# A change to a kernel

A Trainium2 kernel in Tile for eight cores. Each change is traced through the code before it is run; then its result is given, and at the end why.

## The inputs

From the reference program:

~~~python
kernel_name = 'mk_macaron_d1_jaxref_r8_179046'
~~~

The reference program's inputs, by name, type and shape, before any split over the cores:

~~~text
L0_attn_x: bfloat16 [8, 512, 128]
L0_attn_W_qkv: bfloat16 [128, 384]
L0_attn_b_qkv: bfloat16 [384]
L0_attn_W_out: bfloat16 [128, 128]
L0_attn_b_out: bfloat16 [128]
L0_ffn_gate_w: bfloat16 [64, 128]
L0_ffn_gate_b: bfloat16 [64]
L0_ffn_w1: bfloat16 [64, 88, 128]
L0_ffn_w2: bfloat16 [64, 128, 88]
L0_ffn_w3: bfloat16 [64, 88, 128]
L0_ffn_ws1: bfloat16 [176, 128]
L0_ffn_ws2: bfloat16 [128, 176]
L0_ffn_ws3: bfloat16 [176, 128]
~~~

## The kernel

This version passes the check below. Lines that stand in the diff are not repeated here, as marked.

~~~python
import numpy as np
import ml_dtypes
from concourse import mybir, bass, masks
AF = mybir.ActivationFunctionType
ALU = mybir.AluOpType
AX = mybir.AxisListType
BF = mybir.dt.bfloat16
F16 = mybir.dt.float16
F32 = mybir.dt.float32
I16 = mybir.dt.int16
U16 = mybir.dt.uint16
ALLC = ("core_a", "core_b", "hbm")
GROUPS = [list(range(8))]
def input_shard_spec():
    return {
        "L0_attn_x": (ALLC, None, None),
        "L0_ffn_w1": (ALLC, None, None),
        "L0_ffn_w2": (ALLC, None, None),
        "L0_ffn_w3": (ALLC, None, None),
    }
def _consts():
    p = np.arange(128)[:, None]
    m = np.arange(128)[None, :]
    c256 = np.arange(256)[None, :]
    bf = {}
    bf["ident"] = (p == m) * 1.0
    bf["lt"] = (p < m) * 1.0 - 1024.0 * (p == m)
    for b in range(2):
        q = p + 128 * b
        bf["pfx%d" % b] = ((q % 8) == (c256 % 8)) * (q // 8 < c256 // 8) * 1.0
# ... lines 31 to 50 stand in the diff
            w = a.shape[1]
            off[k] = (o, w)
            arrs.append(a)
            pad = (-w) % 4
            if pad:
# ... lines 56 to 65 stand in the diff
        tc.tile_pool(name="wk", bufs=2) as wk,
        tc.tile_pool(name="sm", bufs=4) as sm,
        tc.tile_pool(name="ps", bufs=1, space=bass.MemoryType.PSUM) as psp,
# ... lines 69 to 89 stand in the diff
        def CH(k):
            o, w = o16[k]
            return ch_t[:, o:o + w]
# ... lines 93 to 188 stand in the diff
            mx = sm.tile([128, 4], F32, name="mx")
            nc.vector.tensor_reduce(mx[:], lg[:], axis=AX.X, op=ALU.max)
# ... lines 191 to 196 stand in the diff
            nc.vector.reciprocal(rsm[:], sums[:])
            sel = wk.tile([128, 4, 64], F32, name="sel")
            m8 = sm.tile([128, 4, 8], F32, name="m8")
            msend = wk.tile([128, 8, 4, 8], BF, name="msend")
            wsend = wk.tile([128, 8, 4, 8], BF, name="wsend")
            for j in range(4):
                nc.vector.scalar_tensor_tensor(sel[:, j, :], ex[:, j, :], rsm[:, j:j + 1], gbb[:], op0=ALU.mult, op1=ALU.add)
                nc.vector.max(m8[:, j, :], sel[:, j, :])
                nc.vector.tensor_scalar(msend[:, :, j, :], sel[:, j, :].rearrange("p (s e) -> p s e", s=8), m8[:, j, 5:6], None, op0=ALU.is_ge)
            mrx = wk.tile([128, 256], BF, name="mrx")
            exchange("m", mrx[:].rearrange("p (r f) -> p r f", r=8), msend[:].rearrange("p s j e -> p s (j e)"), "R p S f -> S p R f", "rearrange")
            rq = sm.tile([128, 4], F32, name="rq")
            nc.vector.tensor_scalar(rq[:], rsm[:], 0.25, None, op0=ALU.mult)
            for j in range(4):
# ... lines 211 to 230 stand in the diff
            nc.vector.tensor_scalar(hi[:], P[:], 0x7FF0, None, op0=ALU.bitwise_and)
            LO = wk.tile([128, 32, 16, 8], BF, name="LO")
# ... lines 233 to 246 stand in the diff
            nc.tensor.matmul(ixp[:], lhsT=CH("sel1"), rhs=dm[:].rearrange("p h e -> p e h"), start=True, stop=True)
            idx = wk.tile([128, 33], U16, name="idx")
            nc.vector.memset(idx[:, 32:33], 0)
# ... lines 250 to 375 stand in the diff
                nc.tensor.matmul(stp[:, c, :], lhsT=kt[:, cp, :], rhs=v1[:, cp, :, :], start=(cp == 0), stop=(cp == c))
# ... lines 377 to 418 stand in the diff
~~~

## The check

Each version is built for the chip and then run in the instruction-level simulator with its race detector on. The run must end, and the outputs must be finite and agree with the reference within bounds. A version can fail by a data race, a semaphore race, a deadlock, NaN or inf, wrong values, a read of memory that it has not written, or a refusal by the build. The simulator fills memory that was never written with NaN and refuses most reads of bytes that still belong to an earlier tile. Tile gives a tile its slot at its first write; tiles of one tag take their slots in the order in which the code first writes them, while other ready work may be reordered; a deadlock over slots is found when the kernel is built. The race detector takes semaphore waits and drains, with what follows from them, as order. Queue order serves between TensorE's matmuls and transposes, except in the row-tile case below; on another engine it does not order a compute instruction's write after an earlier compute instruction's read, whatever the distance. It also counts as data races, when nothing orders them, two engines on one PSUM bank and 32-partition quadrant, reads included; two matmuls from different row tiles of one tiling mode into one bank and quadrant; and two Pool instructions in which different Q7 cores both read or both write the same 16 partitions, the cores being counted from each operand's start partition. A wait on an engine's compute instruction covers its earlier compute instructions. Most reads of SBUF or PSUM bytes last written under another tensor's name are refused, padding included.

## Change 1, to the kernel above

~~~diff
--- before.py
+++ after.py
@@ -31,20 +31,20 @@
     bf["cmask"] = (p <= m) * 1.0
     bf["negm"] = (p > m) * -1.0e30
     bf["blk"] = (p // 8 == np.arange(144)[None, :] // 9) * 1.0
-    bf["g8"] = (p // 16 == np.arange(8)[None, :]) * 1.0
     he = np.arange(32)[None, :]
     bf["diag"] = (p % 8 == he % 8) * 1.0
-    c512 = np.arange(512)[None, :]
-    bf["dl"] = ((p % 8 == c512 // 64) & (p // 8 == c512 % 16)) * 1.0
     bf["ones"] = np.ones((128, 128))
     h16 = {}
     h16["v"] = (c256 // 8) * 128 + p - 2048.0
     h16["sel1"] = (p // 8 == m % 16) * 1.0
-    h16["sel2"] = (p % 16 == m % 16) * 1.0
+    h16["ident16"] = (p == m) * 1.0
     f = {}
-    f["bc"] = np.broadcast_to(4097.0 - (c256 // 32) * 512 - (c256 % 8) * 64, (128, 256))
     f["rm"] = ((p // 8) % 4 == np.arange(4)[None, :]) * 1.0
-    f["mhalf"] = np.full((128, 4), -0.5)
+    chh = np.arange(32)[None, :]
+    f["m2"] = (((chh // 2) % 4 == (p % 64) // 16) & (chh % 2 == p // 64)) * 1.0
+    f["rb"] = 1.0 - ((p % 64) - 32.0) ** 2
+    y = np.arange(4096)[None, :]
+    ca = ((p % 64) == y // 64) * np.where(p < 64, 2.0 * ((y % 64) - 32.0), -1.0)
     def pack(d, dt):
         off, o, arrs = {}, 0, []
         for k, a in d.items():
@@ -56,10 +56,10 @@
                 arrs.append(np.zeros((128, pad)))
             o += w + pad
         return np.ascontiguousarray(np.concatenate(arrs, 1)).astype(dt), off
-    return pack(bf, ml_dtypes.bfloat16), pack(h16, np.float16), pack(f, np.float32)
+    return pack(bf, ml_dtypes.bfloat16), pack(h16, np.float16), pack(f, np.float32), np.ascontiguousarray(ca).astype(np.float16)
 def kernel(tc, ins, outs):
     nc = tc.nc
-    (abf, obf), (a16, o16), (af, of) = _consts()
+    (abf, obf), (a16, o16), (af, of), aca = _consts()
     s_q = 8.0 ** -0.5
     with (
         tc.tile_pool(name="cst", bufs=1) as cst,
@@ -69,21 +69,26 @@
     ):
         cnt = [0]
         def ps(tag, shape, dt=F32):
-            n = {"a": 3, "b": 3, "o": 2}[tag]
+            n = {"c": 3, "b": 1, "o": 1}[tag]
             cnt[0] += 1
             return psp.tile(shape, dt, tag=tag, bufs=n, name="ps%d" % cnt[0])
+        warm = cst.tile([128, 1], F32, name="warm")
+        nc.vector.memset(warm[:], 0.0)
+        nc.scalar.activation(warm[:], warm[:], AF.Tanh)
         x0 = cst.tile([128, 4, 128], BF, name="x0")
-        nc.sync.dma_start(out=x0[:], in_=ins["L0_attn_x"][:, :, :].rearrange("o (j p) d -> p (o j) d", p=128))
-        cf_t = cst.tile([128, af.shape[1]], F32, name="cf_t")
-        nc.scalar.dma_start(out=cf_t[:], in_=nc.inline_tensor(af, name="cst_f32")[:, :])
+        xv = ins["L0_attn_x"][:, :, :].rearrange("o (j p) d -> p (o j) d", p=128)
+        nc.sync.dma_start(out=x0[:, 0:2, :], in_=xv[:, 0:2, :])
+        nc.scalar.dma_start(out=x0[:, 2:4, :], in_=xv[:, 2:4, :])
         gw = cst.tile([64, 128], BF, name="gw")
         nc.scalar.dma_start(out=gw[:], in_=ins["L0_ffn_gate_w"][:, :])
+        cb_t = cst.tile([128, abf.shape[1]], BF, name="cb_t")
+        nc.sync.dma_start(out=cb_t[:], in_=nc.inline_tensor(abf, name="cst_bf16")[:, :])
         gbb = cst.tile([128, 64], BF, name="gbb")
         nc.scalar.dma_start(out=gbb[:], in_=ins["L0_ffn_gate_b"][:].unsqueeze(0).broadcast_to([128, 64]))
-        cb_t = cst.tile([128, abf.shape[1]], BF, name="cb_t")
-        nc.sync.dma_start(out=cb_t[:], in_=nc.inline_tensor(abf, name="cst_bf16")[:, :])
+        cf_t = cst.tile([128, af.shape[1]], F32, name="cf_t")
+        nc.sync.dma_start(out=cf_t[:], in_=nc.inline_tensor(af, name="cst_f32")[:, :])
         ch_t = cst.tile([128, a16.shape[1]], F16, name="ch_t")
-        nc.scalar.dma_start(out=ch_t[:], in_=nc.inline_tensor(a16, name="cst_f16")[:, :])
+        nc.sync.dma_start(out=ch_t[:], in_=nc.inline_tensor(a16, name="cst_f16")[:, :])
         def CB(k):
             o, w = obf[k]
             return cb_t[:, o:o + w]
@@ -93,96 +98,97 @@
         def CF(k):
             o, w = of[k]
             return cf_t[:, o:o + w]
+        ws1n = cst.tile([88, 2, 128], BF, name="ws1n")
+        nc.sync.dma_start(out=ws1n[:], in_=ins["L0_ffn_ws1"][:, :].rearrange("(s i) d -> i s d", i=88))
+        ws3n = cst.tile([88, 2, 128], BF, name="ws3n")
+        nc.sync.dma_start(out=ws3n[:], in_=ins["L0_ffn_ws3"][:, :].rearrange("(s i) d -> i s d", i=88))
+        ws2n = cst.tile([128, 176], BF, name="ws2n")
+        nc.sync.dma_start(out=ws2n[:], in_=ins["L0_ffn_ws2"][:, :])
         w1n = cst.tile([88, 8, 128], BF, name="w1n")
         nc.sync.dma_start(out=w1n[:], in_=ins["L0_ffn_w1"][:, :, :].rearrange("e i d -> i e d"))
         w3n = cst.tile([88, 8, 128], BF, name="w3n")
-        nc.scalar.dma_start(out=w3n[:], in_=ins["L0_ffn_w3"][:, :, :].rearrange("e i d -> i e d"))
+        nc.sync.dma_start(out=w3n[:], in_=ins["L0_ffn_w3"][:, :, :].rearrange("e i d -> i e d"))
         w2n = cst.tile([128, 8, 88], BF, name="w2n")
         nc.sync.dma_start(out=w2n[:], in_=ins["L0_ffn_w2"][:, :, :].rearrange("e d i -> d e i"))
-        ws1n = cst.tile([88, 2, 128], BF, name="ws1n")
-        nc.scalar.dma_start(out=ws1n[:], in_=ins["L0_ffn_ws1"][:, :].rearrange("(s i) d -> i s d", i=88))
-        ws3n = cst.tile([88, 2, 128], BF, name="ws3n")
-        nc.sync.dma_start(out=ws3n[:], in_=ins["L0_ffn_ws3"][:, :].rearrange("(s i) d -> i s d", i=88))
-        ws2n = cst.tile([128, 176], BF, name="ws2n")
-        nc.scalar.dma_start(out=ws2n[:], in_=ins["L0_ffn_ws2"][:, :])
+        ca_t = cst.tile([128, 4096], F16, name="ca_t")
+        nc.sync.dma_start(out=ca_t[:], in_=nc.inline_tensor(aca, name="cst_ca")[:, :])
         wqkv = cst.tile([128, 384], BF, name="wqkv")
         nc.sync.dma_start(out=wqkv[:], in_=ins["L0_attn_W_qkv"][:, :])
         wo = cst.tile([128, 128], BF, name="wo")
-        nc.scalar.dma_start(out=wo[:], in_=ins["L0_attn_W_out"][:, :])
+        nc.sync.dma_start(out=wo[:], in_=ins["L0_attn_W_out"][:, :])
         bq = cst.tile([128, 2], BF, name="bq")
         nc.sync.dma_start(out=bq[:], in_=ins["L0_attn_b_qkv"][0:256].rearrange("(s p) -> p s", p=128), allow_slow_non_contiguous=True)
-        brow = cst.tile([1, 384], BF, name="brow")
-        nc.scalar.dma_start(out=brow[:, 0:256], in_=ins["L0_attn_b_qkv"][128:384].unsqueeze(0))
-        nc.scalar.dma_start(out=brow[:, 256:384], in_=ins["L0_attn_b_out"][:].unsqueeze(0))
+        brow = cst.tile([1, 256], BF, name="brow")
+        nc.sync.dma_start(out=brow[:, 0:128], in_=ins["L0_attn_b_qkv"][256:384].unsqueeze(0))
+        nc.sync.dma_start(out=brow[:, 128:256], in_=ins["L0_attn_b_out"][:].unsqueeze(0))
         idf = cst.tile([128, 128], F32, name="idf")
         masks.make_identity(nc, idf[:])
         identb = CB("ident")
+        v1 = cst.tile([128, 4, 16, 9], BF, name="v1")
+        nc.gpsimd.memset(v1[:], 1.0)
         xbig = cst.tile([128, 3 * 4096], BF, name="xbig")
-        ybig = cst.tile([128, 3 * 4096 + 64], BF, name="ybig")
-        nc.gpsimd.memset(ybig[:, 8192:8256], 0.0)
         xall = xbig[:, 4096:8192]
-        yall = ybig[:, 4096:8192 + 1]
+        yall = cst.tile([128, 8, 4, 128], BF, name="yall")
+        Amat = cst.tile([128, 32, 512], BF, name="Amat")
         gwT = cst.tile([128, 64], F32, name="gwT")
-        t = ps("a", [128, 64], BF)
-        nc.tensor.transpose(t[:], gw[:], identb[0:64, 0:64])
-        nc.scalar.copy(gwT[:], t[:])
         bqs = cst.tile([128, 6], F32, name="bqs")
-        def prep_ffn_weights():
-            w1T = cst.tile([128, 8, 88], BF, name="w1T")
-            w3T = cst.tile([128, 8, 88], BF, name="w3T")
-            w2T = cst.tile([88, 8, 128], BF, name="w2T")
-            for src, dst in ((w1n, w1T), (w3n, w3T)):
-                t = ps("b", [128, 8, 88], BF)
-                for e in range(8):
-                    nc.tensor.transpose(t[:, e, :], src[:, e, :], identb[0:88, 0:88])
-                nc.scalar.copy(dst[:], t[:])
-            t = ps("b", [88, 8, 128], BF)
-            for e in range(8):
-                nc.tensor.transpose(t[:, e, :], w2n[:, e, :], identb)
-            nc.scalar.copy(w2T[:], t[:])
+        epsf = 1e-4
+        wts = {}
+        def prep_shared():
             ws1T = cst.tile([128, 2, 88], BF, name="ws1T")
             ws3T = cst.tile([128, 2, 88], BF, name="ws3T")
             ws2T = cst.tile([88, 2, 128], BF, name="ws2T")
-            t = ps("b", [128, 4, 88], BF)
+            t = ps("c", [128, 4, 88], BF)
             for s in range(2):
                 nc.tensor.transpose(t[:, s, :], ws1n[:, s, :], identb[0:88, 0:88])
                 nc.tensor.transpose(t[:, 2 + s, :], ws3n[:, s, :], identb[0:88, 0:88])
             nc.scalar.copy(ws1T[:], t[:, 0:2, :])
             nc.scalar.copy(ws3T[:], t[:, 2:4, :])
-            t = ps("b", [88, 2, 128], BF)
+            t = ps("c", [88, 2, 128], BF)
             for s in range(2):
                 nc.tensor.transpose(t[:, s, :], ws2n[:, s * 88:(s + 1) * 88], identb)
             nc.scalar.mul(ws2T[:], t[:], 0.25)
-            return w1T, w3T, w2T, ws1T, ws3T, ws2T
-        def layernorm(xj, out_ap):
-            st = sm.tile([128, 6], F32, name="st")
-            mv = sm.tile([128, 2], F32, name="mv")
-            ve = sm.tile([128, 1], F32, name="ve")
-            rs = sm.tile([128, 1], F32, name="rs")
-            nc.vector.bn_stats(st[:], xj)
-            nc.vector.bn_aggr(mv[:], st[:])
-            nc.gpsimd.tensor_scalar(ve[:], mv[:, 1:2], 1e-5, None, op0=ALU.add)
-            nc.gpsimd.tensor_tensor(rs[:], ve[:], CF("mhalf")[:, 0:1], op=ALU.pow)
-            nc.vector.tensor_scalar(out_ap, xj, mv[:, 0:1], rs[:, 0:1], op0=ALU.subtract, op1=ALU.mult)
-        wts = [None]
+            wts["s"] = (ws1T, ws3T, ws2T)
+        def prep_experts():
+            w1T = cst.tile([128, 8, 88], BF, name="w1T")
+            w3T = cst.tile([128, 8, 88], BF, name="w3T")
+            w2T = cst.tile([88, 8, 128], BF, name="w2T")
+            for src, dst in ((w1n, w1T), (w3n, w3T)):
+                t = ps("c", [128, 8, 88], BF)
+                for e in range(8):
+                    nc.tensor.transpose(t[:, e, :], src[:, e, :], identb[0:88, 0:88])
+                nc.scalar.copy(dst[:], t[:])
+            t = ps("c", [88, 8, 128], BF)
+            for e in range(8):
+                nc.tensor.transpose(t[:, e, :], w2n[:, e, :], identb)
+            nc.scalar.copy(w2T[:], t[:])
+            wts["e"] = (w1T, w3T, w2T)
+            nc.vector.tensor_scalar(bqs[:, 0:1], bq[:, 0:1], s_q, float(-np.log(s_q)), op0=ALU.mult, op1=ALU.add)
+            nc.vector.tensor_scalar(bqs[:, 1:2], bq[:, 0:1], epsf / s_q, None, op0=ALU.add)
+            nc.vector.tensor_copy(bqs[:, 2:3], bq[:, 1:2])
+            nc.vector.tensor_scalar(bqs[:, 3:4], bq[:, 1:2], epsf, None, op0=ALU.add)
+        def layernorm(xs, outs_):
+            n = len(xs)
+            mv = sm.tile([128, n, 2], F32, name="mv%d" % n)
+            rs = sm.tile([128, n], F32, name="rs%d" % n)
+            for i in range(n):
+                st = sm.tile([128, 6], F32, name="st")
+                nc.vector.bn_stats(st[:], xs[i])
+                nc.vector.bn_aggr(mv[:, i, :], st[:])
+            nc.gpsimd.tensor_scalar(rs[:], mv[:, :, 1], 1e-5, -0.5, op0=ALU.add, op1=ALU.pow)
+            for i in range(n):
+                nc.vector.tensor_scalar(outs_[i], xs[i], mv[:, i, 0:1], rs[:, i:i + 1], op0=ALU.subtract, op1=ALU.mult)
         def exchange(tag, out_ap, in_ap, pat, kind):
             with tc.collective(replica_groups=GROUPS, shared_outs=[out_ap], sems=1, stream=tag) as cc:
                 (recv,) = cc.sems
                 inc = cc.remote_dma_broadcast_einops(out_ap, in_ap, remote_sem=recv, **{kind: pat})
                 cc.wait_inc(recv, inc, acquire=[out_ap])
-        def ffn(xin, xout, emit):
-            xn = wk.tile([128, 4, 128], F32, name="xn")
-            xT32 = wk.tile([128, 512], F32, name="xT32")
-            xTb = wk.tile([128, 512], BF, name="xTb")
-            tp = ps("a", [128, 512])
-            for j in range(4):
-                layernorm(xin[:, j, :], xn[:, j, :])
-                nc.tensor.transpose(tp[:, j * 128:(j + 1) * 128], xn[:, j, :], idf[:])
-            for j in range(2):
-                sl = slice(j * 256, j * 256 + 256)
-                nc.vector.tensor_copy(xT32[:, sl], tp[:, sl])
-                nc.scalar.copy(xTb[:, sl], tp[:, sl])
+        def ffn(xin, xTb, xT32, xout, emit, post):
             exchange("big", xall.rearrange("p (r f) -> p r f", r=8), xTb[:], "R p f -> S p R f", "repeat")
+            if "s" not in wts:
+                t = ps("b", [128, 64], BF)
+                nc.tensor.transpose(t[:], gw[:], identb[0:64, 0:64])
+                nc.vector.tensor_copy(gwT[:], t[:])
             lg = ps("b", [128, 4, 64])
             for j in range(4):
                 nc.tensor.matmul(lg[:, j, :], lhsT=xT32[:, j * 128:(j + 1) * 128], rhs=gwT[:], start=True, stop=True)
@@ -191,6 +197,9 @@
             ex = wk.tile([128, 4, 64], F32, name="ex")
             nc.vector.tensor_tensor(ex[:], lg[:], mx[:].unsqueeze(2).broadcast_to([128, 4, 64]), op=ALU.subtract)
             nc.scalar.activation(ex[:], ex[:], AF.Exp)
+            if "s" not in wts:
+                prep_shared()
+            ws1T, ws3T, ws2T = wts["s"]
             sums = sm.tile([128, 4], F32, name="sums")
             nc.vector.tensor_reduce(sums[:], ex[:], axis=AX.X, op=ALU.add)
             rsm = sm.tile([128, 4], F32, name="rsm")
@@ -211,20 +220,34 @@
                 nc.vector.scalar_tensor_tensor(wsend[:, :, j, :], ex[:, j, :].rearrange("p (s e) -> p s e", s=8), rq[:, j:j + 1], msend[:, :, j, :], op0=ALU.mult, op1=ALU.mult)
             wrx = wk.tile([128, 256], BF, name="wrx")
             exchange("w", wrx[:].rearrange("p (r f) -> p r f", r=8), wsend[:].rearrange("p s j e -> p s (j e)"), "R p S f -> S p R f", "rearrange")
-            if wts[0] is None:
-                wts[0] = prep_ffn_weights()
-            w1T, w3T, w2T, ws1T, ws3T, ws2T = wts[0]
-            tt = ps("b", [128, 2])
+            hs = wk.tile([88, 2, 512], BF, name="hs")
+            def shared(s):
+                AB = ps("c", [88, 2, 512])
+                nc.tensor.matmul(AB[:, 0, :], lhsT=ws1T[:, s, :], rhs=xTb[:], start=True, stop=True)
+                nc.tensor.matmul(AB[:, 1, :], lhsT=ws3T[:, s, :], rhs=xTb[:], start=True, stop=True)
+                th = wk.tile([88, 512], BF, name="ths")
+                nc.scalar.activation(th[:], AB[:, 0, :], AF.Tanh, scale=0.5)
+                nc.vector.scalar_tensor_tensor(th[:], th[:], 1.0, AB[:, 0, :], op0=ALU.add, op1=ALU.mult)
+                nc.vector.tensor_tensor(hs[:, s, :], th[:], AB[:, 1, :], op=ALU.mult)
+            shared(0)
+            if "e" not in wts:
+                prep_experts()
+            w1T, w3T, w2T = wts["e"]
+            pt = ps("b", [128, 260])
+            pos, tt = pt[:, 0:256], pt[:, 256:258]
             for b in range(2):
                 nc.tensor.matmul(tt[:, b:b + 1], lhsT=mrx[:, b * 128:(b + 1) * 128], rhs=CB("ones")[:, 0:1], start=True, stop=True)
             tot = sm.tile([128, 2], BF, name="tot")
-            nc.vector.tensor_copy(tot[:], tt[:])
-            pos = ps("b", [128, 256])
-            nc.tensor.matmul(pos[:], lhsT=CB("lt"), rhs=mrx[:], start=True, stop=False)
+            nc.vector.tensor_copy(tot[:], tt)
+            nc.tensor.matmul(pos, lhsT=CB("lt"), rhs=mrx[:], start=True, stop=False)
             for b in range(2):
-                nc.tensor.matmul(pos[:], lhsT=tot[:, b:b + 1].broadcast_to([128, 128]), rhs=CB("pfx%d" % b), start=False, stop=(b == 1))
+                nc.tensor.matmul(pos, lhsT=tot[:, b:b + 1].broadcast_to([128, 128]), rhs=CB("pfx%d" % b), start=False, stop=(b == 1))
             P = wk.tile([128, 256], I16, name="P")
-            nc.vector.tensor_scalar(P[:], pos[:], 1024.0, None, op0=ALU.add)
+            nc.vector.tensor_scalar(P[:], pos, 1024.0, None, op0=ALU.add)
+            us = wk.tile([128, 256], BF, name="us")
+            nc.gpsimd.tensor_scalar(us[:], P[:], -32, 32, op0=ALU.add, op1=ALU.min)
+            urx = wk.tile([128, 256], BF, name="urx")
+            exchange("v", urx[:].rearrange("p (r f) -> p r f", r=8), us[:].rearrange("p (s f) -> p s f", s=8), "R p S f -> S p R f", "rearrange")
             lo = wk.tile([128, 256], I16, name="lo")
             hi = wk.tile([128, 256], I16, name="hi")
             nc.vector.tensor_scalar(lo[:], P[:], 15, None, op0=ALU.bitwise_and)
@@ -233,14 +256,16 @@
             HI = wk.tile([128, 4, 256], BF, name="HI")
             HV = wk.tile([128, 4, 256], F16, name="HV")
             HW = wk.tile([128, 4, 256], BF, name="HW")
+            for l in range(16):
+                nc.vector.tensor_scalar(LO[:, :, l, :], lo[:].rearrange("p (t e) -> p t e", e=8), float(l), None, op0=ALU.is_equal)
             for h in range(4):
                 nc.vector.tensor_scalar(HI[:, h, :], hi[:], float(16 * h), None, op0=ALU.is_equal)
-            nc.vector.tensor_tensor(HV[:], HI[:], CH("v").unsqueeze(1).broadcast_to([128, 4, 256]), op=ALU.mult)
-            for l in range(16):
-                nc.vector.tensor_scalar(LO[:, :, l, :], lo[:].rearrange("p (t e) -> p t e", e=8), float(l), None, op0=ALU.is_equal)
             tk = ps("b", [128, 32])
-            for T in range(32):
-                nc.tensor.matmul(tk[:], lhsT=LO[:, T, :, :].rearrange("p l e -> p (l e)"), rhs=HV[:, :, T * 8:(T + 1) * 8], start=(T == 0), stop=(T == 31))
+            for b in range(2):
+                bs = slice(b * 128, b * 128 + 128)
+                nc.vector.tensor_tensor(HV[:, :, bs], HI[:, :, bs], CH("v")[:, bs].unsqueeze(1).broadcast_to([128, 4, 128]), op=ALU.mult)
+                for T in range(b * 16, b * 16 + 16):
+                    nc.tensor.matmul(tk[:], lhsT=LO[:, T, :, :].rearrange("p l e -> p (l e)"), rhs=HV[:, :, T * 8:(T + 1) * 8], start=(T == 0), stop=(T == 31))
             dm = wk.tile([128, 4, 8], F16, name="dm")
             nc.vector.tensor_tensor(dm[:].rearrange("p h e -> p (h e)"), tk[:], CB("diag"), op=ALU.mult)
             ixp = ps("b", [128, 8, 4])
@@ -250,126 +275,132 @@
             nc.vector.tensor_scalar(idx[:, 0:32], ixp[:].rearrange("p e h -> p (e h)"), 2048.0, None, op0=ALU.add)
             xg = wk.tile([128, 516], BF, name="xg")
             nc.gpsimd.indirect_copy(xg[:], xall, idx[:], i_know_this_is_slow=True)
-            A = ps("a", [88, 512])
-            B = ps("a", [88, 512])
+            U = wk.tile([128, 4, 2, 64], F16, name="U")
+            uv = urx[:].rearrange("p (s j e) -> p j s e", s=8, j=4)
+            nc.scalar.copy(U[:, :, 0, :].rearrange("p j (s e) -> p j s e", s=8), uv)
+            nc.scalar.activation(U[:, :, 1, :].rearrange("p j (s e) -> p j s e", s=8), uv, AF.Square)
+            vt = ps("c", [128, 512], F16)
+            for j in range(4):
+                nc.tensor.transpose(vt[:, j * 128:(j + 1) * 128], U[:, j, :, :].rearrange("p a e -> p (a e)"), CH("ident16"))
+            VR = wk.tile([128, 512], F16, name="VR")
+            nc.scalar.copy(VR[:], vt[:])
+            def build(k, on_act):
+                t = ps("c", [128, 2, 512])
+                for i in range(2):
+                    q = 2 * k + i
+                    nc.tensor.matmul(t[:, i, :], lhsT=ca_t[:, q * 128:(q + 1) * 128], rhs=VR[:], start=True, stop=True)
+                if on_act:
+                    nc.scalar.activation(Amat[:, 2 * k:2 * k + 2, :], t[:], AF.Relu, bias=CF("rb")[:, 0:1])
+                else:
+                    nc.vector.tensor_scalar(Amat[:, 2 * k:2 * k + 2, :], t[:], CF("rb")[:, 0:1], 0.0, op0=ALU.add, op1=ALU.max)
+            nc.vector.tensor_tensor(HW[:], HI[:], wrx[:].unsqueeze(1).broadcast_to([128, 4, 256]), op=ALU.mult)
+            wq = ps("b", [128, 32])
+            for T in range(32):
+                nc.tensor.matmul(wq[:], lhsT=LO[:, T, :, :].rearrange("p l e -> p (l e)"), rhs=HW[:, :, T * 8:(T + 1) * 8], start=(T == 0), stop=(T == 31))
+            dw = wk.tile([128, 32], F16, name="dw")
+            nc.vector.tensor_tensor(dw[:], wq[:], CB("diag"), op=ALU.mult)
+            build(0, True)
+            wsp = ps("b", [128, 32])
+            nc.tensor.matmul(wsp[:], lhsT=CH("sel1"), rhs=dw[:], start=True, stop=True)
+            wm = wk.tile([128, 4, 4, 2], F32, name="wm")
+            nc.vector.tensor_tensor(wm[:], wsp[:].rearrange("p (h c g) -> p c h g", h=4, c=4), CF("m2").rearrange("p (c h g) -> p c h g", c=4, h=4), op=ALU.mult)
+            W = sm.tile([128, 4], F32, name="W")
+            nc.vector.tensor_reduce(W[:], wm[:].rearrange("p c h g -> p c (h g)"), axis=AX.X, op=ALU.add)
+            for k in range(1, 6):
+                build(k, k % 2 == 0)
+            shared(1)
+            AB = ps("c", [88, 2, 512])
             for e in range(8):
                 sl = slice(e * 64, e * 64 + 64)
-                nc.tensor.matmul(A[:, sl], lhsT=w1T[:, e, :], rhs=xg[:, sl], start=True, stop=True)
-                nc.tensor.matmul(B[:, sl], lhsT=w3T[:, e, :], rhs=xg[:, sl], start=True, stop=True)
+                nc.tensor.matmul(AB[:, 0, sl], lhsT=w1T[:, e, :], rhs=xg[:, sl], start=True, stop=True)
+                nc.tensor.matmul(AB[:, 1, sl], lhsT=w3T[:, e, :], rhs=xg[:, sl], start=True, stop=True)
             th = wk.tile([88, 512], BF, name="th")
             hh = wk.tile([88, 512], BF, name="hh")
+            Y = ps("b", [128, 4, 128])
+            yb = wk.tile([128, 4, 128], BF, name="yb")
             for q in range(2):
                 sl = slice(q * 256, q * 256 + 256)
-                nc.scalar.activation(th[:, sl], A[:, sl], AF.Tanh, scale=0.5)
-                nc.vector.scalar_tensor_tensor(th[:, sl], th[:, sl], 1.0, A[:, sl], op0=ALU.add, op1=ALU.mult)
-                nc.vector.tensor_tensor(hh[:, sl], th[:, sl], B[:, sl], op=ALU.mult)
-            nc.vector.tensor_tensor(HW[:], HI[:], wrx[:].unsqueeze(1).broadcast_to([128, 4, 256]), op=ALU.mult)
-            wq = ps("b", [128, 4, 8])
-            for T in range(32):
-                nc.tensor.matmul(wq[:], lhsT=LO[:, T, :, :].rearrange("p l e -> p (l e)"), rhs=HW[:, :, T * 8:(T + 1) * 8], start=(T == 0), stop=(T == 31))
-            wd = wk.tile([128, 8, 4, 16], BF, name="wd")
-            nc.vector.tensor_tensor(wd[:], wq[:].rearrange("p h e -> p e h").unsqueeze(3).broadcast_to([128, 8, 4, 16]),
-                                    CB("dl").rearrange("p (e h l) -> p e h l", e=8, h=4), op=ALU.mult)
-            wbp = ps("b", [128, 512])
-            nc.tensor.matmul(wbp[:], lhsT=CB("ones"), rhs=wd[:].rearrange("p e h l -> p (e h l)"), start=True, stop=True)
-            wb = wk.tile([128, 512], F32, name="wb")
-            nc.scalar.copy(wb[:], wbp[:])
-            va = wk.tile([128, 256], BF, name="va")
-            vs = wk.tile([128, 256], BF, name="vs")
-            nc.vector.tensor_scalar(va[:], P[:], 64.0, None, op0=ALU.is_lt)
-            nc.vector.scalar_tensor_tensor(vs[:], P[:], 1.0, va[:], op0=ALU.add, op1=ALU.mult)
-            vrx = wk.tile([128, 256], BF, name="vrx")
-            exchange("v", vrx[:].rearrange("p (r f) -> p r f", r=8), vs[:].rearrange("p (s f) -> p s f", s=8), "R p S f -> S p R f", "rearrange")
-            yb = wk.tile([128, 512], BF, name="yb")
-            Y = ps("a", [128, 512])
-            for e in range(8):
-                sl = slice(e * 64, e * 64 + 64)
-                nc.tensor.matmul(Y[:, sl], lhsT=w2T[:, e, :], rhs=hh[:, sl], start=True, stop=True)
-            for q in range(2):
-                sl = slice(q * 256, q * 256 + 256)
-                nc.vector.tensor_tensor(yb[:, sl], Y[:, sl], wb[:, sl], op=ALU.mult)
-            exchange("big", ybig[:, 4096:8192].rearrange("p (r f) -> p r f", r=8), yb[:], "R p f -> S p R f", "repeat")
-            hs = wk.tile([88, 2, 512], BF, name="hs")
-            for s in range(2):
-                A = ps("a", [88, 512])
-                B = ps("a", [88, 512])
-                nc.tensor.matmul(A[:], lhsT=ws1T[:, s, :], rhs=xTb[:], start=True, stop=True)
-                nc.tensor.matmul(B[:], lhsT=ws3T[:, s, :], rhs=xTb[:], start=True, stop=True)
-                th = wk.tile([88, 512], BF, name="th")
-                nc.scalar.activation(th[:], A[:], AF.Tanh, scale=0.5)
-                nc.vector.scalar_tensor_tensor(th[:], th[:], 1.0, A[:], op0=ALU.add, op1=ALU.mult)
-                nc.vector.tensor_tensor(hs[:, s, :], th[:], B[:], op=ALU.mult)
-            vm = wk.tile([128, 256], BF, name="vm")
-            vu = wk.tile([128, 256], F32, name="vu")
-            nc.vector.tensor_scalar(vm[:], vrx[:], 1.0, None, op0=ALU.min)
-            nc.vector.tensor_tensor(vu[:], CF("bc"), vrx[:], op=ALU.subtract)
-            nc.vector.tensor_tensor(vu[:], vu[:], vm[:], op=ALU.mult)
-            g8 = sm.tile([128, 4, 8], F32, name="g8")
+                nc.scalar.activation(th[:, sl], AB[:, 0, sl], AF.Tanh, scale=0.5)
+                nc.vector.scalar_tensor_tensor(th[:, sl], th[:, sl], 1.0, AB[:, 0, sl], op0=ALU.add, op1=ALU.mult)
+                nc.vector.tensor_tensor(hh[:, sl], th[:, sl], AB[:, 1, sl], op=ALU.mult)
+                for e in range(q * 4, q * 4 + 4):
+                    r = 64 * (e % 2)
+                    nc.tensor.matmul(Y[r:r + 64, e // 2, :], lhsT=hh[:, e * 64:e * 64 + 64], rhs=w2T[:, e, :], start=True, stop=True)
+                for c in (2 * q, 2 * q + 1):
+                    if c % 2:
+                        nc.scalar.mul(yb[:, c, :], Y[:, c, :], W[:, c:c + 1])
+                    else:
+                        nc.vector.tensor_scalar(yb[:, c, :], Y[:, c, :], W[:, c:c + 1], None, op0=ALU.mult)
+            exchange("big", yall[:].rearrange("p r c d -> p r (c d)"), yb[:].rearrange("p c d -> p (c d)"), "R p f -> S p R f", "repeat")
+            for k in range(6, 16):
+                build(k, k % 2 == 0)
+            O = ps("o", [128, 4, 128])
             for j in range(4):
-                nc.vector.max(g8[:, j, :], vu[:].rearrange("p (s j e) -> p j s e", s=8, j=4)[:, j, :, :])
-            gx = wk.tile([128, 32, 8], F16, name="gx")
-            nc.vector.scalar_tensor_tensor(gx[:], g8[:].rearrange("p j k -> p (j k)").unsqueeze(2).broadcast_to([128, 32, 8]), -2048.0,
-                                           CB("g8").unsqueeze(1).broadcast_to([128, 32, 8]), op0=ALU.add, op1=ALU.mult)
-            gxp = ps("b", [128, 256])
-            nc.tensor.matmul(gxp[:], lhsT=CH("sel2"), rhs=gx[:].rearrange("p a g -> p (a g)"), start=True, stop=True)
-            gi = wk.tile([128, 4, 64], U16, name="gi")
-            nc.vector.tensor_scalar(gi[:].rearrange("p j k -> p (j k)"), gxp[:], -1.0, 2048.0, op0=ALU.mult, op1=ALU.add)
-            for j in range(4):
-                O = ps("o", [128, 128])
+                js = slice(j * 128, j * 128 + 128)
                 for s in range(2):
-                    nc.tensor.matmul(O[:], lhsT=hs[:, s, j * 128:(j + 1) * 128], rhs=ws2T[:, s, :], start=(s == 0), stop=False)
-                G = wk.tile([128, 768], BF, name="G")
-                nc.gpsimd.indirect_copy(G[:], yall, gi[:, j, 0:48], i_know_this_is_slow=True)
-                for k in range(6):
-                    nc.tensor.matmul(O[:], lhsT=G[:, k * 128:(k + 1) * 128], rhs=identb, start=False, stop=(k == 5))
-                nc.vector.tensor_tensor(xout[:, j, :], xin[:, j, :], O[:], op=ALU.add)
+                    nc.tensor.matmul(O[:, j, :], lhsT=hs[:, s, js], rhs=ws2T[:, s, :], start=(s == 0), stop=False)
+                for q in range(32):
+                    nc.tensor.matmul(O[:, j, :], lhsT=Amat[:, q, js], rhs=yall[:, q // 4, q % 4, :], start=False, stop=(q == 31))
+                nc.vector.tensor_tensor(xout[:, j, :], xin[:, j, :], O[:, j, :], op=ALU.add)
                 emit(j)
+                if j:
+                    post(j - 1)
+            post(3)
         x1 = cst.tile([128, 4, 128], F32, name="x1")
-        ffn(x0, x1, lambda j: None)
-        epsf = 1e-4
-        nc.vector.tensor_scalar(bqs[:, 0:1], bq[:, 0:1], s_q, float(-np.log(s_q)), op0=ALU.mult, op1=ALU.add)
-        nc.vector.tensor_scalar(bqs[:, 1:2], bq[:, 0:1], epsf / s_q, None, op0=ALU.add)
-        nc.vector.tensor_copy(bqs[:, 2:3], bq[:, 1:2])
-        nc.vector.tensor_scalar(bqs[:, 3:4], bq[:, 1:2], epsf, None, op0=ALU.add)
+        xn = cst.tile([128, 4, 128], F32, name="xn")
+        hn = cst.tile([128, 4, 128], BF, name="hn")
+        hT = cst.tile([128, 512], BF, name="hT")
+        qf = cst.tile([128, 512], BF, name="qf")
+        kf = cst.tile([128, 512], BF, name="kf")
+        qm = cst.tile([128, 4, 512], BF, name="qm")
+        kt = cst.tile([128, 4, 128], BF, name="kt")
+        def features(hf):
+            sl = slice(hf * 256, hf * 256 + 256)
+            z2 = ps("c", [128, 2, 512])
+            for i, dst in ((0, qf), (1, kf)):
+                z = z2[:, i, 0:256]
+                nc.tensor.matmul(z, lhsT=wqkv[:, i * 128:(i + 1) * 128], rhs=hT[:, sl], start=True, stop=True)
+            zv = ps("b", [128, 2, 128])
+            for c in range(2):
+                cs = slice((hf * 2 + c) * 128, (hf * 2 + c) * 128 + 128)
+                nc.tensor.matmul(zv[:, c, :], lhsT=hT[:, cs], rhs=wqkv[:, 256:384], start=True, stop=False)
+                nc.tensor.matmul(zv[:, c, :], lhsT=CB("ones")[0:1, :], rhs=brow[:, 0:128], start=False, stop=True)
+            for i, dst in ((0, qf), (1, kf)):
+                z = z2[:, i, 0:256]
+                sc = s_q if i == 0 else 1.0
+                e_ = wk.tile([128, 256], BF, name="e_")
+                r_ = wk.tile([128, 256], BF, name="r_")
+                nc.scalar.activation(e_[:], z, AF.Exp, scale=sc, bias=bqs[:, 2 * i:2 * i + 1])
+                nc.vector.tensor_scalar(r_[:], z, bqs[:, 2 * i + 1:2 * i + 2], epsf / sc, op0=ALU.add, op1=ALU.max)
+                nc.vector.scalar_tensor_tensor(dst[:, sl], e_[:], 1.0 / sc, r_[:], op0=ALU.min, op1=ALU.add)
+            for r in range(4):
+                nc.vector.tensor_scalar(qm[:, r, sl], qf[:, sl], CF("rm")[:, r:r + 1], None, op0=ALU.mult)
+            nc.scalar.copy(v1[:, hf * 2:hf * 2 + 2, :, 0:8], zv[:].rearrange("p c (h f) -> p c h f", h=16))
+            kp = ps("b", [128, 2, 128], BF)
+            for c in range(2):
+                cs = slice((hf * 2 + c) * 128, (hf * 2 + c) * 128 + 128)
+                nc.tensor.transpose(kp[:, c, :], kf[:, cs], identb)
+            nc.scalar.copy(kt[:, hf * 2:hf * 2 + 2, :], kp[:])
+        tpa = {}
+        def post1(j):
+            if j % 2 == 0:
+                tpa[0] = ps("c", [128, 256], BF)
+            nc.tensor.transpose(tpa[0][:, (j % 2) * 128:(j % 2) * 128 + 128], hn[:, j, :], identb)
+            if j % 2:
+                nc.scalar.copy(hT[:, (j - 1) * 128:(j + 1) * 128], tpa[0][:])
+                features(j // 2)
+        xT32 = cst.tile([128, 512], F32, name="xT32")
+        xTb = cst.tile([128, 512], BF, name="xTb")
+        tp = ps("c", [128, 512])
+        for g in range(2):
+            layernorm([x0[:, j, :] for j in (2 * g, 2 * g + 1)], [xn[:, j, :] for j in (2 * g, 2 * g + 1)])
+            for j in (2 * g, 2 * g + 1):
+                nc.tensor.transpose(tp[:, j * 128:(j + 1) * 128], xn[:, j, :], idf[:])
+            sl = slice(g * 256, g * 256 + 256)
+            nc.scalar.copy(xTb[:, sl], tp[:, sl])
+            nc.vector.tensor_copy(xT32[:, sl], tp[:, sl])
+        ffn(x0, xTb, xT32, x1, lambda j: layernorm([x1[:, j, :]], [hn[:, j, :]]), post1)
         x2 = cst.tile([128, 4, 128], F32, name="x2")
-        hn = wk.tile([128, 4, 128], BF, name="hn")
-        hT = wk.tile([128, 512], BF, name="hT")
-        tp = ps("a", [128, 512], BF)
-        for j in range(4):
-            layernorm(x1[:, j, :], hn[:, j, :])
-            nc.tensor.transpose(tp[:, j * 128:(j + 1) * 128], hn[:, j, :], identb)
-        for j in range(2):
-            sl = slice(j * 256, j * 256 + 256)
-            (nc.scalar.copy if j else nc.vector.tensor_copy)(hT[:, sl], tp[:, sl])
-        qf = wk.tile([128, 512], BF, name="qf")
-        kf = wk.tile([128, 512], BF, name="kf")
-        for i, dst in ((0, qf), (1, kf)):
-            z = ps("a", [128, 512])
-            nc.tensor.matmul(z[:], lhsT=wqkv[:, i * 128:(i + 1) * 128], rhs=hT[:], start=True, stop=True)
-            e_ = wk.tile([128, 512], BF, name="e_")
-            r_ = wk.tile([128, 512], BF, name="r_")
-            sc = s_q if i == 0 else 1.0
-            nc.scalar.activation(e_[:], z[:], AF.Exp, scale=sc, bias=bqs[:, 2 * i:2 * i + 1])
-            nc.vector.tensor_scalar(r_[:], z[:], bqs[:, 2 * i + 1:2 * i + 2], epsf / sc, op0=ALU.add, op1=ALU.max)
-            nc.vector.scalar_tensor_tensor(dst[:], e_[:], 1.0 / sc, r_[:], op0=ALU.min, op1=ALU.add)
-        qm = wk.tile([128, 4, 512], BF, name="qm")
-        for r in range(4):
-            nc.vector.tensor_scalar(qm[:, r, :], qf[:], CF("rm")[:, r:r + 1], None, op0=ALU.mult)
-        kt = wk.tile([128, 4, 128], BF, name="kt")
-        v1 = wk.tile([128, 4, 16, 9], BF, name="v1")
-        nc.gpsimd.memset(v1[:], 1.0)
-        for c2 in range(2):
-            z = ps("b", [128, 2, 256])
-            for cc_ in range(2):
-                c = c2 * 2 + cc_
-                nc.tensor.matmul(z[:, cc_, :], lhsT=hT[:, c * 128:(c + 1) * 128], rhs=wqkv[:, 128:384], start=True, stop=False)
-                nc.tensor.matmul(z[:, cc_, :], lhsT=CB("ones")[0:1, :], rhs=brow[:, 0:256], start=False, stop=True)
-            e_ = wk.tile([128, 2, 128], BF, name="e2")
-            r_ = wk.tile([128, 2, 128], BF, name="r2")
-            nc.scalar.activation(e_[:], z[:, :, 0:128], AF.Exp)
-            nc.vector.tensor_scalar(r_[:], z[:, :, 0:128], epsf, epsf, op0=ALU.add, op1=ALU.max)
-            nc.vector.scalar_tensor_tensor(kt[:, c2 * 2:c2 * 2 + 2, :], e_[:], 1.0, r_[:], op0=ALU.min, op1=ALU.add)
-            nc.scalar.copy(v1[:, c2 * 2:c2 * 2 + 2, :, 0:8], z[:, :, 128:256].rearrange("p c (h f) -> p c h f", h=16))
         stp = ps("b", [128, 3, 144])
         for c in range(3):
             for cp in range(c + 1):
@@ -377,42 +408,62 @@
         stt = wk.tile([128, 3, 144], BF, name="stt")
         nc.vector.tensor_tensor(stt[:], stp[:], CB("blk").unsqueeze(1).broadcast_to([128, 3, 144]), op=ALU.mult)
         oT = wk.tile([128, 4, 128], BF, name="oT")
-        for c in range(4):
+        x2T32 = cst.tile([128, 512], F32, name="x2T32")
+        x2Tb = cst.tile([128, 512], BF, name="x2Tb")
+        def scores(c):
             cs = slice(c * 128, c * 128 + 128)
-            ss = []
+            Ss = [ps("c", [128, 2, 4, 128]) for _ in range(2)]
             for g in range(4):
-                S = ps("a", [128, 4, 128])
                 gp = slice(g * 32, g * 32 + 32)
-                on_act = g % 2 == 1
-                nc.tensor.matmul(S[:], lhsT=kf[gp, cs], rhs=qm[gp, :, cs], start=True, stop=not on_act)
-                sb = wk.tile([128, 4, 128], BF, name="sS", bufs=6)
-                if on_act:
-                    nc.tensor.matmul(S[:], lhsT=identb, rhs=CB("negm").unsqueeze(1).broadcast_to([128, 4, 128]), start=False, stop=True)
-                    nc.scalar.activation(sb[:], S[:], AF.Relu)
-                else:
-                    nc.vector.tensor_tensor(sb[:], S[:], CB("cmask").unsqueeze(1).broadcast_to([128, 4, 128]), op=ALU.mult)
-                ss.append(sb)
-            O = ps("o", [128, 16, 9])
+                nc.tensor.matmul(Ss[g // 2][:, g % 2], lhsT=kf[gp, cs], rhs=qm[gp, :, cs], start=True, stop=(g < 2))
+            for g in range(2):
+                nc.tensor.matmul(Ss[1][:, g], lhsT=identb, rhs=CB("negm").unsqueeze(1).broadcast_to([128, 4, 128]), start=False, stop=True)
+            sb = wk.tile([128, 16, 128], BF, name="sS")
+            nc.vector.tensor_tensor(sb[:, 0:8, :], Ss[0][:].rearrange("p g h q -> p (g h) q"), CB("cmask").unsqueeze(1).broadcast_to([128, 8, 128]), op=ALU.mult)
+            nc.scalar.activation(sb[:, 8:16, :], Ss[1][:].rearrange("p g h q -> p (g h) q"), AF.Relu)
+            return sb
+        def finish(c, sb):
+            cs = slice(c * 128, c * 128 + 128)
+            O = ps("o" if c % 2 else "b", [128, 400])
+            Oh = O[:, 0:144].rearrange("p (h f) -> p h f", h=16)
             for h in range(16):
-                nc.tensor.matmul(O[:, h, :], lhsT=ss[h // 4][:, h % 4, :], rhs=v1[:, c, h, :], start=(h == 0), stop=(c == 0 and h == 15))
+                nc.tensor.matmul(Oh[:, h, :], lhsT=sb[:, h, :], rhs=v1[:, c, h, :], start=(h == 0), stop=(c == 0 and h == 15))
             if c:
-                nc.tensor.matmul(O[:], lhsT=qf[:, cs], rhs=stt[:, c - 1, :], start=False, stop=True)
+                nc.tensor.matmul(O[:, 0:144], lhsT=qf[:, cs], rhs=stt[:, c - 1, :], start=False, stop=True)
             dn = sm.tile([128, 16], F32, name="dn")
-            nc.vector.tensor_scalar(dn[:], O[:, :, 8], 1e-6 / s_q, None, op0=ALU.add)
+            nc.vector.tensor_scalar(dn[:], Oh[:, :, 8], 1e-6 / s_q, None, op0=ALU.add)
             nc.vector.reciprocal(dn[:], dn[:])
             on = wk.tile([128, 16, 8], BF, name="on")
-            nc.vector.tensor_tensor(on[:], O[:, :, 0:8], dn[:].unsqueeze(2).broadcast_to([128, 16, 8]), op=ALU.mult)
-            tpo = ps("b", [128, 128], BF)
+            nc.vector.tensor_tensor(on[:], Oh[:, :, 0:8], dn[:].unsqueeze(2).broadcast_to([128, 16, 8]), op=ALU.mult)
+            return O, on
+        def project(c, O, on):
+            tpo = ps("c", [128, 128], BF)
             nc.tensor.transpose(tpo[:], on[:].rearrange("p h f -> p (h f)"), identb)
             nc.scalar.copy(oT[:, c, :], tpo[:])
-            pr = ps("b", [128, 128])
-            nc.tensor.matmul(pr[:], lhsT=oT[:, c, :], rhs=wo[:], start=True, stop=False)
-            nc.tensor.matmul(pr[:], lhsT=CB("ones")[0:1, :], rhs=brow[:, 256:384], start=False, stop=True)
-            nc.vector.tensor_tensor(x2[:, c, :], x1[:, c, :], pr[:], op=ALU.add)
+            pr = O[:, 256:384]
+            nc.tensor.matmul(pr, lhsT=oT[:, c, :], rhs=wo[:], start=True, stop=False)
+            nc.tensor.matmul(pr, lhsT=CB("ones")[0:1, :], rhs=brow[:, 128:256], start=False, stop=True)
+            nc.vector.tensor_tensor(x2[:, c, :], x1[:, c, :], pr, op=ALU.add)
+            layernorm([x2[:, c, :]], [xn[:, c, :]])
+        def trans(c):
+            t = ps("c", [128, 128])
+            nc.tensor.transpose(t[:], xn[:, c, :], idf[:])
+            sl = slice(c * 128, c * 128 + 128)
+            nc.scalar.copy(x2Tb[:, sl], t[:])
+            nc.vector.tensor_copy(x2T32[:, sl], t[:])
+        sbs = scores(0)
+        for c in range(4):
+            O, on = finish(c, sbs)
+            if c < 3:
+                sbs = scores(c + 1)
+            project(c, O, on)
+            if c:
+                trans(c - 1)
+        trans(3)
         x3 = cst.tile([128, 4, 128], BF, name="x3")
         fall = cst.tile([128, 4, 8, 128], BF, name="fall")
         ov = outs[0][:, :, :].rearrange("r (j p) d -> j p r d", p=128)
         def emit(j):
             exchange("o%d" % j, fall[:, j, :, :], x3[:, j, :], "R p f -> S p R f", "repeat")
             nc.sync.dma_start(out=ov[j], in_=fall[:, j, :, :])
-        ffn(x2, x3, emit)
+        ffn(x2, x2Tb, x2T32, x3, emit, lambda j: None)
~~~

### Trace

1. Hunks in order.
   - Constants: `g8`, `dl`, `sel2`, `bc`, `mhalf` go. `ident16`, `m2`, `rb` and a fourth array `ca` [128,4096] fp16 come.
   - `ps` tags become c:3, b:1, o:1. A `warm` activation is added, loads are reordered, `ca_t`, `yall`, `Amat`, `v1` live in `cst`, and `ybig` goes.
   - Weight preparation splits in two. `layernorm` takes lists and uses a fused Pool add/pow.
   - Routing: `pos` and `tt` share one tile `pt`. The "v" exchange moves up and carries `us`. `tk` is built in halves.
   - Combine: `U`, `VR`, `build`, `W`, `Y`, `yb` and matmuls with `Amat` replace the gather through `gi`.
   - Attention: `features`, `post1`, `scores`, `finish`, `project`, `trans`.

2. Do removed names survive? The `CB` reads are ident, lt, pfx, cmask, negm, blk, diag, ones. The `CH` reads are v, sel1, ident16, and the `CF` reads are rm, m2, rb. All are packed. `brow` now holds v bias at 0:128 and out bias at 128:256, and its two readers use those ranges.

3. PSUM space. The largest "c" tile is [128,2,512] F32, 4096 bytes, two banks; three of them take six. "b" peaks at `Y`, 2048 bytes, one bank. "o" is [128,4,128], one bank. The total is 8 of 8 banks.

4. SBUF space.
   - `cst` up to the transposed weights is about 95,456 bytes: `Amat` 32768, `xbig` 24576, `ca_t` and `yall` 8192 each.
   - x1 through xTb add 16384, and x2 through fall add 14336, giving 126,176.
   - One `wk` set is about 37.8 KB (LO 8192, sS 4096); doubled, about 75.7 KB. `sm` adds near 2.2 KB.
   - The sum is about 204,000 against about 212,800 usable, a margin of nearly 9 KB.

5. Can a one-slot tag deadlock?
   - In `ffn`, "b" goes gwT transpose, lg, pt, tk, ixp, wq, wsp, Y. Each tile's last reader is written before the next tile's first write, and no reader needs a later "b" tile.
   - In `features`, `zv` ends with the copy into `v1`, then `kp` takes the slot.
   - In attention, `finish(0)` takes "b" and keeps it until `project(0)`. Between them `scores(1)` and `tpo` use only "c". `finish(1)` takes "o", free since the last x1 add. `finish(2)` takes "b" after `project(0)`. The last trip, c=3, has "o" after `project(1)`.
   - For "c", `scores` takes two slots and frees them through `sb`. `tpa[0]` spans post(0) to post(1), with no "c" first write between. No cycle appears.

6. Does `pos` disturb `tt`? `tot` is copied on VectorE from the bank where the `lt` matmul opens with start=True. The flag clears bits and leaves data, as the Trainium skill's PSUM page says, so `tt` remains. Simultaneous access would collide, but both are in the one tile `pt`, and Tile serializes two engines on one bank of a tensor. The same covers `Y` read by ACT and DVE and `O[:, j]` read while j+1 is written.

7. Accumulation groups.
   - `O[:, j, :]` runs two shared matmuls, then q=0..31, closing before j+1 starts, so a later bit clear cannot hurt an open group.
   - `Oh`: h=0 clears the bank, h=1..15 overwrite disjoint columns, and the `qf` matmul adds on all 144. `pr` starts in that bank only after `on` is read, through `tpo` and `oT`.
   - `tk` stays one group from T=0 to 31 across the two halves, with no other TensorE write to "b" between.

8. Row tiles. In `scores`, `kf[gp, cs]` has K=32 at 0, 32, 64, 96. g=0,1 go to the two banks of `Ss[0]`, g=2,3 to those of `Ss[1]`. No two row tiles share a bank. The mask matmul is full-height and follows into g=2,3. `Y[r:r+64]` uses K=88 throughout and column tiles 0 and 64, in different quadrants.

9. Is the selection arithmetic right?
   - A selected token has P equal to its slot; an unselected one has 1024 plus a count. `us` = min(P-32, 32), so slots 0..63 become -32..31, and the rest, overflow included, become 32. All are exact in bf16.
   - The received layout is (s, j, e), so `U[:, j, 0, s*8+e]` is indexed by global expert, and part 1 holds the square, at most 1024, exact in fp16.
   - For row p of block q, y = 128q+p: the product gives 2s'u - u² with s' = p%64-32. Adding `rb` = 1-s'² gives 1-(s'-u)². Relu yields 1 on equality, else 0.
   - u=32 against s'=31 gives 0. Exact.

10. Do the rows match `yall`? Block q reads `yall[:, q//4, q%4, :]`, core r and chunk c, q=4r+c. Row p of `Y` chunk c is local expert 2c+p//64, hence global 8r+2c+p//64 = 2q+p//64. Slot p%64 follows hh column e*64+slot, and `idx` orders columns as e*64+h*16+l. They agree for q=0, 13 and 31.

11. `W`. `wsp[m, h*8+e]` is the weight at l=m%16. With e=2c+g, `m2` at c*8+h*2+g keeps h=(p%64)//16 and g=p//64. The reduction gives one weight per row and chunk. Empty slots get 0, and `Amat` has a zero row there.

12. Uninitialised reads. `yb` is written for c=0..3 over 128 partitions before the exchange. `Amat` blocks 0..15 pairs cover q=0..31: build(0), 1..5, 6..15. `v1` is filled with 1.0, then columns 0:8 are overwritten, leaving the ninth. `bqs[:, 0:4]` is written in `prep_experts`, before `features`. `hT` halves are written before their own `features`. `z2` is read only at 0:256.

13. Is `kt` equivalent? It was exp/max features of the k projection plus bias; now it is the transpose of `kf`, which uses `bqs[:, 2]` and `bqs[:, 3]`. Same formula.

14. Cross-core reuse. A core's second x send depends on its received `yall`, which each peer sends after its `xg` gather, so `xall` has been read by then. `urx` gets the other `wk` slot in the second call. The ordering inside `tc.collective` is not printed.

15. Operand legality. Pool touches only SBUF in `us` and `rs`. Wide reads of two PSUM banks by one DVE or ACT instruction are allowed by the Trainium skill's advanced page. The fp16 transposes have fp16 identity and output. Integer immediates in `us` and the `nc.scalar.mul` with `W[:, c:c+1]` rest on builder handling; ACT itself takes a per-partition scale, and immediates are fp32.

16. Weighing. No step ended in a fault. The riskiest new access is the bank shared by `pos` and `tt`, closed by both being slices of `pt = ps("b", [128, 260])`. Small doubts remain on the fused Pool pow and those operand forms. The forecast is a pass.

Verdict before the run: it passes the check (chance of passing: 80 in 100).

### Result

The version was refused by the build.

~~~text
AssertionError: tensor_scalar on nc.gpsimd: op0=add and op1=pow must each be one of bypass, add, subtract, mult, max, min, is_equal, is_gt, is_ge, is_le, is_lt, the Pool engine's TENSOR_SCALAR op set (neuron-cc: NCC_IXCG966 "Instruction engine check failed (Pool)"; a bit-vector op pair is a Vector-engine-only form there, NCC_IBIR766). not_equal and the bit-vector ops run on nc.vector.tensor_scalar; divide, pow, mod and abs_max on neither engine's tensor_scalar
~~~

## Trying a fix

The message says that a Pool `tensor_scalar` with `op0=add` and `op1=pow` is outside the Pool TENSOR_SCALAR op set, and that `pow` is on neither engine's `tensor_scalar`. Change 1 brought it about in `layernorm`, by fusing `1e-5` and `-0.5` into one `nc.gpsimd.tensor_scalar`. The earlier version added `1e-5` in a `tensor_scalar` and raised to the power in a Pool `tensor_tensor` against `CF("mhalf")`, which the check accepted; `add` itself is in the listed set. Step 16 only doubted the form. A repair that keeps `pow` has to supply that second instruction and a tensor of -0.5, since `mhalf` is gone. Moving the call to VectorE would not do. A small memset tile in `cst` keeps the list form of `layernorm` without waiting for `cf_t`. The other printed Pool `tensor_scalar`, for `us`, uses `add` and `min`, both listed.

~~~diff
--- before.py
+++ after.py
@@ -75,4 +75,6 @@
         warm = cst.tile([128, 1], F32, name="warm")
         nc.vector.memset(warm[:], 0.0)
+        mhalf = cst.tile([128, 2], F32, name="mhalf")
+        nc.vector.memset(mhalf[:], -0.5)
         nc.scalar.activation(warm[:], warm[:], AF.Tanh)
         x0 = cst.tile([128, 4, 128], BF, name="x0")
@@ -176,5 +178,7 @@
                 nc.vector.bn_stats(st[:], xs[i])
                 nc.vector.bn_aggr(mv[:, i, :], st[:])
-            nc.gpsimd.tensor_scalar(rs[:], mv[:, :, 1], 1e-5, -0.5, op0=ALU.add, op1=ALU.pow)
+            ve = sm.tile([128, n], F32, name="ve%d" % n)
+            nc.gpsimd.tensor_scalar(ve[:], mv[:, :, 1], 1e-5, None, op0=ALU.add)
+            nc.gpsimd.tensor_tensor(rs[:], ve[:], mhalf[:, 0:n], op=ALU.pow)
             for i in range(n):
                 nc.vector.tensor_scalar(outs_[i], xs[i], mv[:, i, 0:1], rs[:, i:i + 1], op0=ALU.subtract, op1=ALU.mult)
~~~

The Pool `tensor_scalar` keeps only `add`, and `pow` returns to the `tensor_tensor` form that the kernel before the change used. `n` is 1 or 2, so `mhalf[:, 0:n]` has the right width. The new tiles take about 288 bytes per partition against a margin near 9 KB. Both Pool operands start at partition 0. The refusal came early in the build, so a later operand form, a bank race or a slot fault may still show. Chance of passing: 66 in 100.

The patched version passed the check.

The run confirms that the build accepts the split, and that the slots, values and ordering the forecast left open hold in the simulator; the patched version was not run on a chip. The patch cures the fault for the check. It gives up only the fusion: each `layernorm` call issues two Pool instructions again. Restoring `mhalf` among the packed constants would be another place, untested here.

## Why change 1 failed

The rule that decides the case comes from the message: each op of a Pool `tensor_scalar` has to be in the listed set, and an op's place in another instruction of that engine does not count. Before the change, `layernorm` gave its `tensor_scalar` the add alone and took the power in a `tensor_tensor` with a -0.5 operand, so the rule never applied to `pow`.

On a chip. The build refuses this version, so no program exists and nothing reaches a chip.

The trace in hindsight. Step 15 went wrong. It wrote "Pool touches only SBUF in `us` and `rs`", which tests the memory and not the operation, and passed the fused line without quoting it. Step 16 named "the fused Pool pow" as a small doubt, yet forecast a pass. Step 1 had noted the fusion, and no step compared it with the removed lines.

Those lines gave a reason to stop: the passing kernel kept a constant of -0.5, `mhalf`, only to feed a `tensor_tensor` with `ALU.pow`, while the add beside it took an immediate. That hinted that the immediate form of `pow` was unavailable, though it did not prove it; the listed set itself is stated only in the message.

The patched version keeps every line that the trace examined outside `layernorm` and passed, the integer immediates in `us` and the `nc.scalar.mul` with `W[:, c:c+1]` included.

To carry over. For any `tensor_scalar` on Pool, fused or not, check each of op0 and op1 against the op set for that instruction on that engine; `pow` accepted in a Pool `tensor_tensor` does not make it legal in `tensor_scalar`.
